# A change to a kernel

A Trainium2 kernel in raw Bass. Each change is traced through the code before it is run; then its result is given, and at the end why.

## The inputs

The reference program's inputs, by name, type and shape:

~~~text
x: float32 [128, 256, 512]
ctx_1024: float32 [128, 256, 512]
L0_xattn_igate_w: float32 [8, 1536]
L0_xattn_igate_b: float32 [8]
L0_xattn_fgate_w: float32 [8, 1536]
L0_xattn_fgate_b: float32 [8]
L0_xattn_out_w: float32 [512]
L0_ffn_kernel: bfloat16 [512, 512]
L0_ffn_input_scale: float32 [1]
L0_ffn_kernel_scale: float32 [1]
L0_ffn_bias: bfloat16 [512]
~~~

## The kernel

This version passes the check below. Parts that the changes do not touch are left out, as marked.

~~~python
import math
from contextlib import ExitStack
import concourse.bass as bass
from concourse import mybir
P = 128
GROUP = 4
RING = 8
X_RING = 4
EARLY = 4
C_RING = 4
FIRST, LAST = -10, 4
ROUNDING = 9
class Batch:
    def __init__(self, k):
        self.k = k
    def __add__(self, d):
        return Batch(self.k + d)
    def __sub__(self, d):
        return Batch(self.k - d)
    def exists(self, batches):
        return 0 <= self.k < batches
    def follows(self, batches):
        return self.k >= batches
    def count(self, each, done, unit=1):
        return each * (self.k // unit) + done
class Step:
    def __init__(self, sem, unit=1):
        self.sem, self.unit = sem, unit
    def of(self, batch):
        return self.sem, batch.count(1, 1, self.unit)
def build_kernel(nc, x, ctx, keys, gate_w, gate_b, out_w, ffn_w, s_in, s_k, bias,
                 c_ident, c_gsel, c_hsel, out):
    f32, bf16, fp8, i32 = mybir.dt.float32, mybir.dt.bfloat16, mybir.dt.float8e4, mybir.dt.int32
    ALU, ACT = mybir.AluOpType, mybir.ActivationFunctionType
    B, S, E = x.shape
    NH = gate_w.shape[3] // 2
    DH = E // NH
    T = S // P
    C = E // P
    F = ffn_w.shape[1]
    R = GROUP * NH
    U = 2
    W = DH + 1
    Q = P // 2
    HEAD = 3 * Q
    EPS, LN_EPS = 1e-6, 1e-5
    Q_SCALE = DH ** -0.5
    TOP = 1e17
    N_SCALE = math.sqrt(LN_EPS * DH)
    WIDE_PIECES = C * S // P
    assert (T, C, U, DH) == (2, 4, 2, 64)
    es = ExitStack()
    with es:
        def sb(name, shape, dt=f32):
            return es.enter_context(nc.sbuf_tensor(name, shape, dt))
        def sem(name):
            return es.enter_context(nc.semaphore(name))
        def step(name):
            return Step(sem(name))
        def scan_step(name):
            return Step(sem(name), GROUP)
# ... lines 62 to 78 left out
        ncs = sb("ncs", [R, S])
        ex = sb("ex", [R, 2 * S])
        top_neg = sb("top_neg", [R, 1])
        am = sb("am", [P, 2, 2 * S])
        facs = sb("facs", [P, 2, GROUP, 4, NH])
        k_w = sb("k_w", [P, E])
        dec = sb("dec", [P, 2, 4, U * HEAD])
# ... lines 86 to 103 left out
        ident = sb("ident", [P, P])
        ident_bf = sb("ident_bf", [P, P], bf16)
        gsel = sb("gsel", [P, GROUP, 2 * R])
        hsel_f = sb("hsel_f", [P, R])
        hsel = sb("hsel", [P, R], bf16)
        hsel_neg = sb("hsel_neg", [P, R], bf16)
        later = sb("later", [P, P], bf16)
        w_gates = sb("w_gates", [P, 3, C, 2 * NH])
        w_x = sb("w_x", [P, C, 32])
        w_c = sb("w_c", [P, C, 32])
        b_if = sb("b_if", [P, 1])
# ... lines 115 to 131 left out
        def banks(name, n):
            return es.enter_context(nc.psum_tensor(name, [P, n, 512], f32))
# ... lines 134 to 147 left out
        scan_consts_in, weights_in = sem("scan_consts_in"), sem("weights_in")
        pool_set, dve_set = sem("pool_set"), sem("dve_set")
# ... lines 150 to 157 left out
        z_abs_set, z_exp_set, z_log_set = scan_step("z_abs_set"), scan_step("z_exp_set"), scan_step("z_log_set")
        z_relu_set, ncs_set, a_set, max_set = (scan_step(n) for n in ("z_relu_set", "ncs_set", "a_set", "max_set"))
        exponents = scan_step("exponents")
        rest_set = [scan_step(f"rest_set{i}") for i in range(2)]
        exps_set, facs_turned, facs_kept = scan_step("exps_set"), scan_step("facs_turned"), scan_step("facs_kept")
        keys_weighed, state_summed, state_kept = step("keys_weighed"), step("state_summed"), step("state_kept")
        args = [step(f"args{q}") for q in range(4)]
# ... lines 165 to 183 left out
        block = es.enter_context(nc.Block())
        def slots(slot, *mode):
            for index in range(FIRST, B + LAST):
                slot(Batch(index), *mode)
# ... lines 188 to 192 left out
        def live(b):
            return b.exists(B)
        def scans(b):
            return b.k % GROUP == 0 and b.exists(B)
        def gate_rows(f, t):
            return slice((2 * t + f) * R, (2 * t + f + 1) * R)
        def heads(ap):
            return ap.rearrange("p (h d) -> p h d", d=DH)
# ... lines 201 to 204 left out
        def head_sums(b):
            return g_sb[:, b.k % 2, :, :, 0:U * W:U * W - 1].rearrange("p t c u -> p (t c) u")
        def factors(b, k):
            return facs[:, b.k // GROUP % 2, b.k % GROUP, k, :]
        def values(b, t):
            return c_sb[:, b.k % C_RING, t, :, 1:1 + U * DH]
        N_FFN_W_SET = ROUNDING * C
        N_POOL_SET, N_FIRST_SET, N_SCAN_SET, N_DVE_SET = 8, 11, 14, 25
        N_WIDE = ROUNDING * WIDE_PIECES
        @block.sync
        def _(sp):
            def rows_of(t, b):
                return t[bass.ds(b.k, 1), :, :].rearrange("o (t p) e -> p (o t) e", p=P)
            def begin_x(b):
                r = b.k % X_RING
                if b.follows(X_RING):
                    sp.wait_ge(*q_normed.of(b - X_RING))
                sp.dma_start(x_sb[:, r, :, :], rows_of(x, b)).then_inc(x_in[r], 16)
            def load_x(b):
# ... lines 224 to 229 left out
            def context(b):
                return ctx[bass.ds(b.k, 1), :, :, :, :].rearrange("o p t c e -> p (o t) c e")
            def load_c(b):
                r = b.k % C_RING
                if b.follows(C_RING):
                    sp.wait_ge(*keys_weighed.of(b - C_RING))
                    sp.wait_ge(*summed[1].of(b - C_RING))
                sp.dma_start(c_sb[:, r, :, :, :], context(b)).then_inc(c_in[r], 16)
            def begin_keys(b):
                r = b.k % RING
                if b.follows(RING):
                    sp.wait_ge(*scored[1].of(b - RING))
                sp.dma_start(kT[:, r, :, :], keys[bass.ds(b.k, 1), :, :, :].rearrange("o p c s -> p (o c) s")).then_inc(keys_in[r], 16)
# ... lines 243 to 245 left out
            def load_first(b):
                r = b.k % 2
                if b.follows(2):
                    sp.wait_ge(*summed[1].of(b - 2))
                for t in range(T):
                    rows = slice(t * Q, (t + 1) * Q)
                    sp.dma_start(c_first[rows, r, t, :, :], context(b)[rows, t, :, :]).then_inc(first_in[r], 16)
            def store(b):
                sp.wait_ge(*out_set[1].of(b))
                sp.dma_start(rows_of(out, b), o_sb[:, b.k % 2, :, :]).then_inc(stored, 16)
            sp.dma_start(w_gates[:, :, :, :], gate_w).then_inc(gate_w_in, 16)
            sp.dma_start(ident[:, :], c_ident).then_inc(gate_w_in, 16)
            for col, s in ((0, s_in), (1, s_k)):
                sp.dma_start(sc[:, col:col + 1], s.partition_broadcast(P)).then_inc(scales_in, 16)
            for index in range(EARLY):
                begin_x(Batch(index))
                begin_keys(Batch(index))
                if index == 0:
                    for t, src in ((b_if, gate_b), (hsel_f, c_hsel)):
                        sp.dma_start(t[:, :], src).then_inc(scan_consts_in, 16)
                    sp.dma_start(gsel[:, :, :], c_gsel).then_inc(scan_consts_in, 16)
            sp.dma_start(w_ffn[:, :, :], ffn_w.rearrange("(c p) f -> p c f", p=P)).then_inc(weights_in, 16)
            sp.dma_start(b_ffn[:, :], bias.partition_broadcast(P)).then_inc(weights_in, 16)
            sp.dma_start(w_out[:, :], out_w.partition_broadcast(P)).then_inc(weights_in, 16)
            sp.wait_ge(pool_set, N_POOL_SET)
            def slot(m):
                if live(m + 10):
                    load_x(m + 10)
                if live(m - 2):
                    load_own(m - 2)
                if live(m + 7):
                    load_keys(m + 7)
                if live(m + 1):
                    load_first(m + 1)
                if live(m + 3):
                    load_c(m + 3)
                if live(m - 3):
                    store(m - 3)
            slots(slot)
            sp.wait_ge(stored, 16 * B)
        @block.tensor
        def _(pe):
# ... lines 288 to 304 left out
            def gates(b):
# ... lines 306 to 309 left out
                for w, src, first in ((w_x, qT, True), (w_c, kT, False)):
                    for c in range(C):
                        last = mm(part_ps[32 * c:32 * c + 32, :], w[:, c, :], src[:, r, c, :],
                                  start=first, stop=not first)
                last.then_inc(gates_summed.sem, 1)
            def scan_rows(b):
                pe.wait_ge(*gates_kept.of(b + (GROUP - 1)))
                if not b.follows(GROUP):
                    pe.wait_ge(scan_consts_in, 48)
                if b.follows(GROUP):
                    pe.wait_ge(*facs_kept.of(b - GROUP))
                for j in range(GROUP):
                    for t in range(T):
                        for f in range(2):
                            last = mm(rows_ps[(2 * t + f) * R:(2 * t + f + 1) * R, :], gsel[:, j, f * R:(f + 1) * R],
                                      g_part[:, j, t * P:(t + 1) * P], start=j == 0, stop=j == GROUP - 1)
                last.then_inc(rows_summed.sem, 1)
            def scan_turn(b):
                pe.wait_ge(*exps_set.of(b))
                pe.sem_inc(pe_passed, 1)
                for i in range(4):
                    last = turn(facs_ps[:, i * R:(i + 1) * R], ex[:, i * P:(i + 1) * P], ident[0:R, 0:R])
                last.then_inc(facs_turned.sem, 1)
            def arg(b, q):
                j, g = b.k % GROUP, b.k // GROUP % 2
                row = j * NH + 2 * U * (q // U) + q % U
                tops = am[:, g, :].bitcast(bf16).rearrange("p (s two) -> p s two", two=2)[:, :, 1]
                mine = hsel[:, row:row + U + 1:U]
                out = arg_ps[:, 0:U * HEAD].rearrange("p (h s n) -> p h s n", h=2, s=3)
                low, high = out[0:Q], out[Q:P]
                if q == 0:
                    pe.wait_ge(*rest_set[1].of(b))
                    if not b.follows(1):
                        pe.wait_ge(dve_set, N_SCAN_SET)
                    if b.follows(1):
                        pe.wait_ge(*decays[3].of(b - 1))
                else:
                    pe.wait_ge(*decays[q - 1].of(b))
                two = mine.unsqueeze(2).unsqueeze(3).broadcast_to([P, 2, 2, Q])
                one = mine.unsqueeze(2).broadcast_to([P, 2, Q])
                mm(low[:, :, 0:2, :], tops[:, 0:Q], two, start=True, stop=False)
                mm(high[:, :, 0::2, :], tops[:, 2 * Q:3 * Q], two, start=True, stop=False)
                mm(low[:, :, 2, :], tops[:, 3 * Q:4 * Q], one, start=False, stop=False)
                mm(high[:, :, 1, :], tops[:, Q:2 * Q], one, start=False, stop=False)
                for h in range(2):
                    neg = hsel_neg[:, row + U * h:row + U * h + 1].broadcast_to([P, Q])
                    mm(low[:, h, 0:2, :], neg, tops[:, S:S + 2 * Q], start=False, stop=False)
                    mm(high[:, h, 0::2, :], neg, tops[:, S + 2 * Q:S + 4 * Q], start=False, stop=False)
                    mm(low[:, h, 2, :], neg, tops[:, S + 3 * Q:S + 4 * Q], start=False, stop=False)
                    mm(high[:, h, 1, :], neg, tops[:, S + Q:S + 2 * Q], start=False, stop=False)
                mm(low[:, :, 0::2, :], ident_bf[:, 0:Q], later[:, 0:Q].unsqueeze(1).unsqueeze(2).broadcast_to([P, 2, 2, Q]),
                   start=False, stop=True)
                mm(high[:, :, 0:2, :], ident_bf[:, Q:P], later[:, Q:P].unsqueeze(1).unsqueeze(2).broadcast_to([P, 2, 2, Q]),
                   start=False, stop=True).then_inc(args[q].sem, 1)
            def scores(b, p):
                r = b.k % RING
                if p:
# ... lines 367 to 483 left out
        def _(act):
# ... lines 485 to 493 left out
            def keep_gates(b):
                act.wait_ge(*gates_summed.of(b))
                if b.follows(GROUP):
                    act.wait_ge(*rows_summed.of(b - GROUP))
                af(g_part[:, b.k % GROUP, :], part_ps, ACT.Copy).then_inc(gates_kept.sem, 1)
            def decay(b, q):
                act.wait_ge(*args[q].of(b))
                if b.follows(2):
                    act.wait_ge(*summed[1].of(b - 2))
                af(dec[:, b.k % 2, q, :], arg_ps[:, 0:U * HEAD], ACT.Exp).then_inc(decays[q].sem, 1)
# ... lines 504 to 508 left out
            def keep_heads(b):
                act.wait_ge(*summed[0].of(b))
                if b.follows(2):
                    act.wait_ge(*h_centred[0].of(b - 2))
                af(tile_heads(b, 0), by_head(work_ps), ACT.Copy)
                af(floors_ps.rearrange("p (t h) -> p t h", t=T), facs[:, b.k // GROUP % 2, b.k % GROUP, 0:T, :],
                   ACT.Copy).then_inc(heads_kept[0].sem, 1)
# ... lines 516 to 520 left out
            def x_rstds(b):
                act.wait_ge(*x_log.of(b))
                if b.follows(2):
                    act.wait_ge(*q_normed.of(b - 2))
                af(r1[:, b.k % 2, :], log1[:, :], ACT.Exp, scale=-0.5, bias=ln_qs[:, :]).then_inc(x_rstd.sem, 1)
# ... lines 526 to 535 left out
            def scan_abs(b):
                act.wait_ge(*rows_summed.of(b))
                if not b.follows(GROUP):
                    act.wait_ge(dve_set, N_SCAN_SET)
                if b.follows(GROUP):
                    act.wait_ge(*ncs_set.of(b - GROUP))
                for t in range(T):
                    rows = gate_rows(1, t)
                    done = af(z_abs[:, t * P:(t + 1) * P], rows_ps[rows, :], ACT.Abs, bias=b_if[rows, :])
                done.then_inc(z_abs_set.sem, 1)
            def scan_relu(b):
                act.wait_ge(*rows_summed.of(b))
                if not b.follows(GROUP):
                    act.wait_ge(dve_set, N_SCAN_SET)
                if b.follows(GROUP):
                    act.wait_ge(*ncs_set.of(b - GROUP))
                for t in range(T):
                    rows = gate_rows(1, t)
                    done = af(z_relu[:, t * P:(t + 1) * P], rows_ps[rows, :], ACT.Relu, bias=b_neg[rows, :], scale=-1.0)
                done.then_inc(z_relu_set.sem, 1)
            def scan_exp(b):
                act.wait_ge(*z_abs_set.of(b))
                af(z_abs[:, :], z_abs[:, :], ACT.Exp, scale=-1.0).then_inc(z_exp_set.sem, 1)
            def scan_log(b):
                act.wait_ge(*z_exp_set.of(b))
                af(z_abs[:, :], z_abs[:, :], ACT.Ln, bias=1.0).then_inc(z_log_set.sem, 1)
            def scan_exps(b):
                g = b.k // GROUP % 2
                a, mx = am[0:R, g, 0:S], am[0:R, g, S:2 * S]
                act.wait_ge(*exponents.of(b))
                af(ex[:, 0:S], ex[:, 0:S], ACT.Exp)
                af(ex[:, S:S + P], mx[:, P:S], ACT.Exp, scale=-1.0, bias=mx[:, P - 1:P])
                af(ex[:, S + P:2 * S], a[:, 0:P], ACT.Exp, bias=top_neg[:, :]).then_inc(exps_set.sem, 1)
            def keep_facs(b):
                act.wait_ge(*facs_turned.of(b))
# ... lines 571 to 615 left out
            def slot(m):
# ... lines 617 to 620 left out
                if scans(m + 4):
                    scan_abs(m + 4)
                    scan_relu(m + 4)
                if scans(m + 2):
                    scan_exps(m + 2)
                if live(m):
                    normaliser_square(m)
# ... lines 628 to 663 left out
                    x_rstds(m + 10)
                if live(m + 2):
                    decay(m + 2, 2)
                if live(m + 8):
                    keep_gates(m + 8)
            slots(slot)
        @block.vector
        def _(dve):
# ... lines 672 to 674 left out
            def setup(ins):
                done[0] += 1
                ins.then_inc(dve_set, 1)
                dve.wait_ge(dve_set, done[0])
# ... lines 679 to 692 left out
            assert done[0] == N_FIRST_SET
            def scan_constants():
                done[0] = N_FIRST_SET
                dve.wait_ge(scan_consts_in, 48)
                setup(ve.tensor_copy(hsel[:, :], hsel_f[:, :]))
                setup(ts(b_neg[:, :], b_if[:, :], -1.0, None, ALU.mult))
                setup(ts(hsel_neg[:, :], hsel_f[:, :], -1.0, None, ALU.mult))
                assert done[0] == N_SCAN_SET
            def ffn_bias():
                done[0] = N_SCAN_SET
                dve.wait_ge(weights_in, 48)
                for part in range(3):
                    setup(ve.memset(b_rows[32 * part:32 * part + 1, :], 1.0))
                setup(ve.reciprocal(s_rec[:, :], s_out[:, :]))
                setup(ts(f_val, b_ffn[:, :], s_rec[:, :], None, ALU.mult))
                setup(ve.tensor_copy(b_high, f_val))
                setup(tt(f_mag, f_val, b_high, ALU.subtract))
                setup(ve.tensor_copy(b_mid, f_mag))
                setup(ve.tensor_copy(b_parts[0:32, :], b_high[0:32, :]))
                setup(ve.tensor_copy(b_parts[32:64, :], b_mid[32:64, :]))
                setup(tt(b_parts[64:96, :], f_mag[64:96, :], b_mid[64:96, :], ALU.subtract))
                assert done[0] == N_DVE_SET
# ... lines 715 to 724 left out
            def ffn_weights(c):
                steps = [0]
                def step(ins):
                    steps[0] += 1
                    ins.then_inc(ffn_w_set, 1)
                    dve.wait_ge(ffn_w_set, c * ROUNDING + steps[0])
                round_e4m3fn(w_ffn[:, c, :], w_ffn[:, c, :], s_inv[:, 1:2], f_val, f_mag, f_tmp, step)
# ... lines 732 to 747 left out
            def norm_scale(b):
                dve.wait_ge(*x_rstd.of(b))
                if b.follows(2):
                    dve.wait_ge(*q_normed.of(b - 2))
                for t in range(T):
                    done = ts(nb1[:, b.k % 2, t:t + 1], mv1[:, b.k % 2, t, 0:1], r1[:, b.k % 2, t:t + 1], -1.0, ALU.mult, ALU.mult)
                done.then_inc(x_shift.sem, 1)
            def matrix(b, p):
                mine = dec[:, b.k % 2, U * p:U * p + U, :]
                dve.wait_ge(*scored[p].of(b))
                dve.wait_ge(*decays[U * p + 1].of(b))
                tt(mine, qk_ps[:, :, 0:U * HEAD], mine, ALU.mult).then_inc(weighted[p].sem, 1)
            def carried(b):
                dve.wait_ge(*crossed.of(b))
                if b.follows(1):
                    dve.wait_ge(*heads_kept[1].of(b - 1))
                fac = factors(b, 2).rearrange("p (h u) -> p u h", u=U)
                tt(carry[:, :, :, :], by_head(work_ps), fac.unsqueeze(3).broadcast_to([P, U, NH // U, W]),
                   ALU.mult).then_inc(carried_over.sem, 1)
            def keep_heads(b):
                dve.wait_ge(*summed[1].of(b))
                if b.follows(2):
                    dve.wait_ge(*h_centred[1].of(b - 2))
                tt(tile_heads(b, 1), by_head(work_ps), carry[:, :, :, :], ALU.add).then_inc(heads_kept[1].sem, 1)
            def normaliser(b):
                dve.wait_ge(*heads_kept[0].of(b))
                dve.wait_ge(*heads_kept[1].of(b))
                stt(h_n0.rearrange("p (c u) -> p c u", u=U), head_sums(b), -1.0, floors_ps.rearrange("p (c u) -> p c u", u=U),
                    ALU.mult, ALU.max).then_inc(n_floored.sem, 1)
# ... lines 777 to 782 left out
            def head_stats(b, t):
                dve.wait_ge(*heads_kept[t].of(b))
                if b.follows(1):
                    dve.wait_ge(*h_centred[t].of(b - 1))
                    dve.wait_ge(*h_var.of(b - 1))
                for c in range(C):
                    first = t * NH + U * c
                    done = ve.bn_stats(bn_h[:, first:first + U, :].rearrange("p u k -> p (u k)"),
                                       g_sb[:, b.k % 2, t, c, 1:1 + U * DH].rearrange("p (u d) -> p d u", u=U))
                done.then_inc(h_stats[t].sem, 1)
            def head_centre(b, t):
                dve.wait_ge(*h_stats[t].of(b))
                if t == 0 and b.follows(2):
                    dve.wait_ge(*out_set[1].of(b - 2))
                mean = bn_h[:, t * NH:(t + 1) * NH, 1].rearrange("p (c u) -> p c u", u=U)
                tt(x1[:, b.k % 2, t, :].rearrange("p (c u d) -> p c u d", c=C, u=U),
                   g_sb[:, b.k % 2, t, :, 1:1 + U * DH].rearrange("p c (u d) -> p c u d", u=U),
                   mean.unsqueeze(3).broadcast_to([P, C, U, DH]), ALU.subtract).then_inc(h_centred[t].sem, 1)
            def mix_stats(b, t):
                dve.wait_ge(*x1_set[t].of(b))
                if t == 0 and b.follows(1):
                    dve.wait_ge(*m_moments.of(b - 1))
                done = ve.bn_stats(bn2[:, t, :], x1[:, b.k % 2, t, :])
                if t == T - 1:
                    done.then_inc(m_stats.sem, 1)
# ... lines 808 to 814 left out
            def mix_scale(b):
                dve.wait_ge(*m_rstd.of(b))
                if b.follows(1):
                    dve.wait_ge(*z_set.of(b - 1))
                for t in range(T):
                    done = ts(nb2[:, t:t + 1], mv2[:, t, 0:1], r2[:, t:t + 1], -1.0, ALU.mult, ALU.mult)
                done.then_inc(m_shift.sem, 1)
            def quantise_wide(b):
                pieces = zq_wide.rearrange("p c s -> p (c s)").rearrange("p (i n) -> p i n", i=WIDE_PIECES)
                z_pieces = zt_ps.rearrange("p (i n) -> p i n", i=WIDE_PIECES)
                steps = [0]
                def step(ins):
                    steps[0] += 1
                    ins.then_inc(wide_steps, 1)
                    if steps[0] < N_WIDE:
                        dve.wait_ge(wide_steps, b.count(N_WIDE, steps[0]))
                dve.wait_ge(*z_quantised.of(b))
                if b.follows(1):
                    dve.wait_ge(wide_steps, b.count(N_WIDE, 0))
                for i in range(WIDE_PIECES):
                    round_e4m3fn(pieces[:, i, :], z_pieces[:, i, :], s_inv[:, 0:1], wide_val,
                                 wide_mag, wide_tmp, step)
            def finish(b, t):
                dve.wait_ge(*y_summed[t].of(b))
                stt(o_sb[:, b.k % 2, t, :], y_ps, s_out[:, :], x1[:, b.k % 2, t, :], ALU.mult,
                    ALU.add).then_inc(out_set[t].sem, 1)
            def scan_sums(b):
                dve.wait_ge(*z_log_set.of(b))
                dve.wait_ge(*z_relu_set.of(b))
                if b.follows(GROUP):
                    dve.wait_ge(*exponents.of(b - GROUP))
                ve.tensor_tensor_scan(ncs[:, :], z_abs[:, :], z_relu[:, :], 0.0, ALU.add,
                                      ALU.add).then_inc(ncs_set.sem, 1)
            def scan_a(b):
                g = b.k // GROUP % 2
                dve.wait_ge(*ncs_set.of(b))
                if b.follows(2 * GROUP):
                    dve.wait_ge(*args[3].of(b - (GROUP + 1)))
                for t in range(T):
                    cols = slice(t * P, (t + 1) * P)
                    done = stt(am[0:R, g, cols], rows_ps[gate_rows(0, t), :], b_if[0:R, :], ncs[:, cols], ALU.add, ALU.add)
                done.then_inc(a_set.sem, 1)
            def scan_max(b):
                g = b.k // GROUP % 2
                a, mx = am[0:R, g, 0:S], am[0:R, g, S:2 * S]
                dve.wait_ge(*a_set.of(b))
                ve.tensor_tensor_scan(mx, a, a, -3.0e38, ALU.max, ALU.max).then_inc(max_set.sem, 1)
            def scan_exponents(b):
                g = b.k // GROUP % 2
                mx = am[0:R, g, S:2 * S]
                dve.wait_ge(*max_set.of(b))
                if b.follows(GROUP):
                    dve.wait_ge(*facs_turned.of(b - GROUP))
                top = am[0:R, g, S + P - 1:S + P]
                ts(top_neg[:, :], top, -1.0, None, ALU.mult)
                tt(ex[:, 0:S], ncs[:, :], mx, ALU.subtract).then_inc(exponents.sem, 1)
            def scan_rest(b, n):
                g = b.k // GROUP % 2
                dve.wait_ge(*(rest_set[0] if n else max_set).of(b))
                if b.follows(2 * GROUP):
                    dve.wait_ge(*args[3].of(b - (GROUP + 1)))
                rows = am[n * R:(n + 1) * R, g, :]
                top = rows.bitcast(bf16).rearrange("p (s two) -> p s two", two=2)[:, :, 1]
                tt(am[(n + 1) * R:(n + 2) * R, g, :], rows, top, ALU.subtract).then_inc(rest_set[n].sem, 1)
            def slot(m, wide_z):
                if m.k == FIRST + 1:
                    scan_constants()
                if m.k == FIRST + 4:
                    ffn_bias()
                if m.k in range(FIRST + 4, FIRST + 4 + C):
                    ffn_weights(m.k - (FIRST + 4))
                if live(m - 1):
                    matrix(m - 1, 1)
                if live(m + 9):
# ... lines 889 to 892 left out
                    finish(m - 4, 1)
                if live(m - 3):
                    mix_stats(m - 3, 1)
                if scans(m + 1):
                    scan_max(m + 1)
                if scans(m + 2):
                    scan_sums(m + 2)
                if live(m - 3):
# ... lines 901 to 908 left out
                    mix_scale(m - 3)
                if live(m - 1):
                    carried(m - 1)
                if scans(m + 1):
                    scan_rest(m + 1, 0)
                if live(m - 2):
                    head_centre(m - 2, 1)
                if live(m):
                    matrix(m, 0)
                if live(m - 1):
                    keep_heads(m - 1)
                    head_stats(m - 1, 0)
                    normaliser(m - 1)
                if scans(m + 1):
                    scan_rest(m + 1, 1)
                if live(m + 8):
                    norm_scale(m + 8)
                if live(m - 1):
# ... lines 927 to 930 left out
                    head_stats(m - 1, 1)
                if scans(m + 2):
                    scan_a(m + 2)
                if live(m - 3) and wide_z:
                    quantise_wide(m - 3)
                if live(m - 3):
                    finish(m - 3, 0)
            slots_by_range(dve, slot)
        @block.gpsimd
        def _(pool):
            pl = nc.gpsimd
            pl.memset(c_first[:, :, :, :, :], 0.0).then_inc(pool_set, 1)
            pl.memset(b_parts[:, :], 0.0).then_inc(pool_set, 1)
            pl.memset(b_rows[:, :], 0.0).then_inc(pool_set, 1)
            pl.memset(w_x[:, :, :], 0.0).then_inc(pool_set, 1)
            pl.memset(am[:, :, :], 0.0).then_inc(pool_set, 1)
            pl.memset(w_c[:, :, :], 0.0).then_inc(pool_set, 1)
            pl.memset(later[:, :], -1e30).then_inc(pool_set, 1)
            pool.wait_ge(pool_set, 7)
            pl.affine_select(out=later[:, :], in_=later[:, :], compare_op=ALU.is_ge, fill=0.0, base=-1,
                             pattern=[[-1, P]], channel_multiplier=1).then_inc(pool_set, 1)
            pool.wait_ge(weights_in, 48)
            def weigh_keys(b):
                pool.wait_ge(*facs_kept.of(b))
                pool.wait_ge(c_in[b.k % C_RING], b.count(16, 16, C_RING))
                if b.follows(1):
                    pool.wait_ge(*state_summed.of(b - 1))
                pl.tensor_tensor(k_w[:, :].rearrange("p (c u d) -> p c u d", c=C, u=U),
                                 values(b, 0).rearrange("p c (u d) -> p c u d", u=U),
                                 factors(b, 3).rearrange("p (c u) -> p c u", u=U).unsqueeze(3).broadcast_to([P, C, U, DH]),
                                 ALU.mult).then_inc(keys_weighed.sem, 1)
            def head_norm(b, t):
                pool.wait_ge(*h_rstd.of(b))
                pool.wait_ge(*h_centred[t].of(b))
                h = heads(x1[:, b.k % 2, t, :])
                pl.tensor_tensor(h, h, h_r[:, t * NH:(t + 1) * NH].unsqueeze(2).broadcast_to([P, NH, DH]), ALU.mult).then_inc(h_normed[t].sem, 1)
            def head_var(b):
                pool.wait_ge(*h_stats[0].of(b))
                pool.wait_ge(*h_stats[1].of(b))
                pool.wait_ge(*n_squared.of(b))
                if b.follows(1):
                    pool.wait_ge(*h_logged.of(b - 1))
                pl.tensor_tensor(h_v[:, :], h_n2[:, :], bn_h[:, :, 2], ALU.add).then_inc(h_var.sem, 1)
            def scale_heads(b, t):
                pool.wait_ge(*h_normed[t].of(b))
                h = x1[:, b.k % 2, t, :]
                pl.tensor_tensor(h, h, w_out[:, :], ALU.mult).then_inc(h_scaled[t].sem, 1)
            def residual(b, t):
                pool.wait_ge(*h_scaled[t].of(b))
                pool.wait_ge(own_in[b.k % 2], b.count(16, 16, 2))
                pl.tensor_tensor(x1[:, b.k % 2, t, :], x1[:, b.k % 2, t, :], o_sb[:, b.k % 2, t, :],
                                 ALU.add).then_inc(x1_set[t].sem, 1)
            def slot(m):
                if live(m + 7):
                    residual(m + 7, 1)
                if live(m + 10):
                    weigh_keys(m + 10)
                if live(m + 8):
                    head_norm(m + 8, 0)
                    scale_heads(m + 8, 0)
                    head_norm(m + 8, 1)
                    scale_heads(m + 8, 1)
                if live(m + 9):
                    head_var(m + 9)
                if live(m + 8):
                    residual(m + 8, 0)
            slots(slot)
def shape_constants(n_heads):
    import numpy as np
    rows = GROUP * n_heads
    ident = np.eye(P, dtype=np.float32)
    gsel = np.zeros((P, GROUP, 2 * rows), np.float32)
    for chunk in range(P // 32):
        for j in range(GROUP):
            for h in range(n_heads):
                gsel[32 * chunk + h, j, j * n_heads + h] = 1
                gsel[32 * chunk + n_heads + h, j, rows + j * n_heads + h] = 1
    hsel = np.zeros((P, rows), np.float32)
    for part in range(3):
        for row in range(rows):
            hsel[part * rows + row, row] = 1
    return {"c_ident": ident, "c_gsel": gsel, "c_hsel": hsel}
def laid_out(ctx):
    import numpy as np
    B, S, E = ctx.shape
    T, C = S // P, E // P
    halves = ctx.reshape(B, T, 2, P // 2, E)
    rows = np.stack([halves[:, 0], halves[:, 1, ::-1]], axis=3)
    ones = np.ones((B, P, T, C, 1), ctx.dtype)
    rows = np.concatenate([ones, rows.reshape(B, P, T, C, P), ones], axis=4)
    columns = ctx.reshape(B, S, C, P).transpose(0, 3, 2, 1)
    return np.ascontiguousarray(rows), np.ascontiguousarray(columns)
def gate_tables(igate_w, igate_b, fgate_w, fgate_b):
    import numpy as np
    both = np.concatenate([igate_w, fgate_w])
    w = both.reshape(both.shape[0], 3, -1, P).transpose(3, 1, 2, 0)
    rows = np.concatenate([np.tile(igate_b, GROUP), np.tile(fgate_b, GROUP)])
    return np.ascontiguousarray(w), np.ascontiguousarray(np.tile(rows, P // rows.size).reshape(P, 1))
GATES = ["igate_w", "igate_b", "fgate_w", "fgate_b"]
INPUTS = ["L0_xattn_out_w", "L0_ffn_kernel", "L0_ffn_input_scale", "L0_ffn_kernel_scale", "L0_ffn_bias"]
def kernel(**inputs):
# ... lines 1032 to 1035 left out
    given = {"x": np.ascontiguousarray(inputs["x"])}
    given["ctx"], given["keys"] = laid_out(inputs["ctx_1024"])
    given["gate_w"], given["gate_b"] = gate_tables(*(inputs[f"L0_xattn_{gate}"] for gate in GATES))
    given.update({name: np.ascontiguousarray(inputs[name]) for name in INPUTS})
    given.update(shape_constants(given["gate_w"].shape[3] // 2))
    arrays, args = {}, []
    for name, a in given.items():
        arrays[f"in_{name}"] = a
        args.append(nc.dram_tensor(f"in_{name}", a.shape, mybir.dt.from_np(a.dtype), kind="ExternalInput").ap())
    args.append(nc.dram_tensor("out_0", given["x"].shape, mybir.dt.float32, kind="ExternalOutput").ap())
# ... lines 1046 to 1049 left out
~~~

## The check

Each version is built for the chip and then run in the instruction-level simulator with its race detector on. The run must end, and the outputs must be finite and agree with the reference within bounds. A version can fail by a data race, a semaphore race, a deadlock, NaN or inf, wrong values, a read of memory that it has not written, or a refusal by the build. The simulator fills memory that was never written with NaN and refuses most reads of bytes that still belong to an earlier tile.

## Change 1, to the kernel above

~~~diff
--- before.py
+++ after.py
@@ -8,7 +8,9 @@
 X_RING = 4
 EARLY = 4
 C_RING = 4
-FIRST, LAST = -10, 4
+FIRST, LAST = -12, 4
+CONSTANTS_AT, WEIGHTS_AT = -9, -6
+PART_RING = 2
 ROUNDING = 9
 class Batch:
     def __init__(self, k):
@@ -29,7 +31,7 @@
     def of(self, batch):
         return self.sem, batch.count(1, 1, self.unit)
 def build_kernel(nc, x, ctx, keys, gate_w, gate_b, out_w, ffn_w, s_in, s_k, bias,
-                 c_ident, c_gsel, c_hsel, out):
+                 c_ident, c_gsel, c_keys, c_queries, out):
     f32, bf16, fp8, i32 = mybir.dt.float32, mybir.dt.bfloat16, mybir.dt.float8e4, mybir.dt.int32
     ALU, ACT = mybir.AluOpType, mybir.ActivationFunctionType
     B, S, E = x.shape
@@ -43,6 +45,13 @@
     W = DH + 1
     Q = P // 2
     HEAD = 3 * Q
+    SPAN = 6 * Q
+    PARTS = 3 * NH
+    KEY_ROWS = slice(Q, Q + PARTS)
+    QUERY_ROWS = slice(Q + PARTS, Q + 2 * PARTS)
+    ROWS = Q + 2 * PARTS
+    OWN = 3 * NH * SPAN + SPAN
+    IMAGE = NH * OWN
     EPS, LN_EPS = 1e-6, 1e-5
     Q_SCALE = DH ** -0.5
     TOP = 1e17
@@ -79,7 +88,13 @@
         ncs = sb("ncs", [R, S])
         ex = sb("ex", [R, 2 * S])
         top_neg = sb("top_neg", [R, 1])
-        am = sb("am", [P, 2, 2 * S])
+        am = sb("am", [R, 2, 2 * S])
+        rest = sb("rest", [R, 2 * S])
+        parts = sb("parts", [R, 3, 2 * S], bf16)
+        arg_keys = sb("arg_keys", [ROWS, PART_RING, S], bf16)
+        arg_queries = sb("arg_queries", [ROWS, PART_RING, NH, SPAN], bf16)
+        key_parts = nc.dram_tensor("key_parts", (2, GROUP, NH, 3, S), bf16).ap()
+        query_parts = nc.dram_tensor("query_parts", (2, GROUP, IMAGE), bf16).ap()
         facs = sb("facs", [P, 2, GROUP, 4, NH])
         k_w = sb("k_w", [P, E])
         dec = sb("dec", [P, 2, 4, U * HEAD])
@@ -104,10 +119,6 @@
         ident = sb("ident", [P, P])
         ident_bf = sb("ident_bf", [P, P], bf16)
         gsel = sb("gsel", [P, GROUP, 2 * R])
-        hsel_f = sb("hsel_f", [P, R])
-        hsel = sb("hsel", [P, R], bf16)
-        hsel_neg = sb("hsel_neg", [P, R], bf16)
-        later = sb("later", [P, P], bf16)
         w_gates = sb("w_gates", [P, 3, C, 2 * NH])
         w_x = sb("w_x", [P, C, 32])
         w_c = sb("w_c", [P, C, 32])
@@ -158,7 +169,9 @@
         z_abs_set, z_exp_set, z_log_set = scan_step("z_abs_set"), scan_step("z_exp_set"), scan_step("z_log_set")
         z_relu_set, ncs_set, a_set, max_set = (scan_step(n) for n in ("z_relu_set", "ncs_set", "a_set", "max_set"))
         exponents = scan_step("exponents")
-        rest_set = [scan_step(f"rest_set{i}") for i in range(2)]
+        high_set, rest_set, middle_set, parts_set = (scan_step(n) for n in ("high_set", "rest_set", "middle_set", "parts_set"))
+        blank_in, parts_stored = sem("blank_in"), sem("parts_stored")
+        parts_in = [sem(f"parts_in{r}") for r in range(PART_RING)]
         exps_set, facs_turned, facs_kept = scan_step("exps_set"), scan_step("facs_turned"), scan_step("facs_kept")
         keys_weighed, state_summed, state_kept = step("keys_weighed"), step("state_summed"), step("state_kept")
         args = [step(f"args{q}") for q in range(4)]
@@ -206,11 +219,17 @@
             return g_sb[:, b.k % 2, :, :, 0:U * W:U * W - 1].rearrange("p t c u -> p (t c) u")
         def factors(b, k):
             return facs[:, b.k // GROUP % 2, b.k % GROUP, k, :]
+        def image(g, j):
+            return query_parts[g, j, 0:PARTS * NH * SPAN].rearrange("(p n) -> p n", p=PARTS)
+        def own_columns(g, at, n):
+            own = query_parts[g, :, :].rearrange("j (h o) -> (j h) o", h=NH)[:, 0:3 * NH * SPAN]
+            return own.rearrange("r (n c) -> r n c", n=3)[:, :, at:at + n]
         def values(b, t):
             return c_sb[:, b.k % C_RING, t, :, 1:1 + U * DH]
         N_FFN_W_SET = ROUNDING * C
-        N_POOL_SET, N_FIRST_SET, N_SCAN_SET, N_DVE_SET = 8, 11, 14, 25
+        N_POOL_SET, N_FIRST_SET, N_SCAN_SET, N_DVE_SET = 5, 11, 12, 23
         N_WIDE = ROUNDING * WIDE_PIECES
+        N_PARTS, N_BLANK = 16 * 4, 16 * (2 * PART_RING + 2)
         @block.sync
         def _(sp):
             def rows_of(t, b):
@@ -250,6 +269,24 @@
                 for t in range(T):
                     rows = slice(t * Q, (t + 1) * Q)
                     sp.dma_start(c_first[rows, r, t, :, :], context(b)[rows, t, :, :]).then_inc(first_in[r], 16)
+            def store_parts(b):
+                g = b.k // GROUP % 2
+                sp.wait_ge(*parts_set.of(b))
+                if b.follows(2 * GROUP):
+                    for last in range(1, PART_RING + 1):
+                        before = b - (GROUP + last)
+                        sp.wait_ge(parts_in[before.k % PART_RING], before.count(32, 32, PART_RING))
+                sp.dma_start(key_parts[g, :, :, :, :].rearrange("j h n s -> (j h) n s"), parts[:, :, 0:S]).then_inc(parts_stored, 16)
+                for to, at, n in ((0, 0, S), (S, Q, Q), (S + Q, 3 * Q, Q)):
+                    sp.dma_start(own_columns(g, to, n), parts[:, :, S + at:S + at + n]).then_inc(parts_stored, 16)
+            def load_parts(b):
+                r, g, j = b.k % PART_RING, b.k // GROUP % 2, b.k % GROUP
+                sp.wait_ge(parts_stored, b.count(N_PARTS, N_PARTS, GROUP))
+                if b.follows(PART_RING):
+                    sp.wait_ge(*args[3].of(b - PART_RING))
+                sp.dma_start(arg_keys[KEY_ROWS, r, :], key_parts[g, j, :, :, :].rearrange("h n s -> (h n) s")).then_inc(parts_in[r], 16)
+                sp.dma_start(arg_queries[QUERY_ROWS, r, :, :].rearrange("p h s -> p (h s)"),
+                             image(g, j)).then_inc(parts_in[r], 16)
             def store(b):
                 sp.wait_ge(*out_set[1].of(b))
                 sp.dma_start(rows_of(out, b), o_sb[:, b.k % 2, :, :]).then_inc(stored, 16)
@@ -261,9 +298,15 @@
                 begin_x(Batch(index))
                 begin_keys(Batch(index))
                 if index == 0:
-                    for t, src in ((b_if, gate_b), (hsel_f, c_hsel)):
-                        sp.dma_start(t[:, :], src).then_inc(scan_consts_in, 16)
+                    sp.dma_start(b_if[:, :], gate_b).then_inc(scan_consts_in, 16)
                     sp.dma_start(gsel[:, :, :], c_gsel).then_inc(scan_consts_in, 16)
+            for r in range(PART_RING):
+                sp.dma_start(arg_keys[:, r, :], c_keys).then_inc(blank_in, 16)
+                sp.dma_start(arg_queries[:, r, :, :].rearrange("p h s -> p (h s)"), c_queries).then_inc(blank_in, 16)
+            for g in range(2):
+                sp.dma_start(query_parts[g, :, 0:PARTS * NH * SPAN],
+                             c_queries[QUERY_ROWS, :].rearrange("p n -> (p n)").unsqueeze(0).broadcast_to([GROUP, PARTS * NH * SPAN])).then_inc(blank_in, 16)
+            sp.wait_ge(blank_in, N_BLANK)
             sp.dma_start(w_ffn[:, :, :], ffn_w.rearrange("(c p) f -> p c f", p=P)).then_inc(weights_in, 16)
             sp.dma_start(b_ffn[:, :], bias.partition_broadcast(P)).then_inc(weights_in, 16)
             sp.dma_start(w_out[:, :], out_w.partition_broadcast(P)).then_inc(weights_in, 16)
@@ -279,6 +322,10 @@
                     load_first(m + 1)
                 if live(m + 3):
                     load_c(m + 3)
+                if live(m + 1):
+                    load_parts(m + 1)
+                if scans(m + 2):
+                    store_parts(m + 2)
                 if live(m - 3):
                     store(m - 3)
             slots(slot)
@@ -315,7 +362,7 @@
             def scan_rows(b):
                 pe.wait_ge(*gates_kept.of(b + (GROUP - 1)))
                 if not b.follows(GROUP):
-                    pe.wait_ge(scan_consts_in, 48)
+                    pe.wait_ge(scan_consts_in, 32)
                 if b.follows(GROUP):
                     pe.wait_ge(*facs_kept.of(b - GROUP))
                 for j in range(GROUP):
@@ -331,36 +378,22 @@
                     last = turn(facs_ps[:, i * R:(i + 1) * R], ex[:, i * P:(i + 1) * P], ident[0:R, 0:R])
                 last.then_inc(facs_turned.sem, 1)
             def arg(b, q):
-                j, g = b.k % GROUP, b.k // GROUP % 2
-                row = j * NH + 2 * U * (q // U) + q % U
-                tops = am[:, g, :].bitcast(bf16).rearrange("p (s two) -> p s two", two=2)[:, :, 1]
-                mine = hsel[:, row:row + U + 1:U]
+                r = b.k % PART_RING
+                first = 2 * U * (q // U) + q % U
+                mine = slice(first, first + U + 1, U)
                 out = arg_ps[:, 0:U * HEAD].rearrange("p (h s n) -> p h s n", h=2, s=3)
                 low, high = out[0:Q], out[Q:P]
                 if q == 0:
-                    pe.wait_ge(*rest_set[1].of(b))
-                    if not b.follows(1):
-                        pe.wait_ge(dve_set, N_SCAN_SET)
+                    pe.wait_ge(parts_in[r], b.count(32, 32, PART_RING))
                     if b.follows(1):
                         pe.wait_ge(*decays[3].of(b - 1))
                 else:
                     pe.wait_ge(*decays[q - 1].of(b))
-                two = mine.unsqueeze(2).unsqueeze(3).broadcast_to([P, 2, 2, Q])
-                one = mine.unsqueeze(2).broadcast_to([P, 2, Q])
-                mm(low[:, :, 0:2, :], tops[:, 0:Q], two, start=True, stop=False)
-                mm(high[:, :, 0::2, :], tops[:, 2 * Q:3 * Q], two, start=True, stop=False)
-                mm(low[:, :, 2, :], tops[:, 3 * Q:4 * Q], one, start=False, stop=False)
-                mm(high[:, :, 1, :], tops[:, Q:2 * Q], one, start=False, stop=False)
-                for h in range(2):
-                    neg = hsel_neg[:, row + U * h:row + U * h + 1].broadcast_to([P, Q])
-                    mm(low[:, h, 0:2, :], neg, tops[:, S:S + 2 * Q], start=False, stop=False)
-                    mm(high[:, h, 0::2, :], neg, tops[:, S + 2 * Q:S + 4 * Q], start=False, stop=False)
-                    mm(low[:, h, 2, :], neg, tops[:, S + 3 * Q:S + 4 * Q], start=False, stop=False)
-                    mm(high[:, h, 1, :], neg, tops[:, S + Q:S + 2 * Q], start=False, stop=False)
-                mm(low[:, :, 0::2, :], ident_bf[:, 0:Q], later[:, 0:Q].unsqueeze(1).unsqueeze(2).broadcast_to([P, 2, 2, Q]),
-                   start=False, stop=True)
-                mm(high[:, :, 0:2, :], ident_bf[:, Q:P], later[:, Q:P].unsqueeze(1).unsqueeze(2).broadcast_to([P, 2, 2, Q]),
-                   start=False, stop=True).then_inc(args[q].sem, 1)
+                tops = arg_queries[:, r, mine, :].rearrange("p h (s n) -> p h s n", n=Q)
+                mm(low[:, :, 0:2, :], arg_keys[:, r, 0:Q], tops[:, :, 0:2, :], start=True, stop=True)
+                mm(high[:, :, 0::2, :], arg_keys[:, r, 2 * Q:3 * Q], tops[:, :, 2:4, :], start=True, stop=True)
+                mm(low[:, :, 2, :], arg_keys[:, r, 3 * Q:4 * Q], tops[:, :, 5, :], start=True, stop=True)
+                mm(high[:, :, 1, :], arg_keys[:, r, Q:2 * Q], tops[:, :, 4, :], start=True, stop=True).then_inc(args[q].sem, 1)
             def scores(b, p):
                 r = b.k % RING
                 if p:
@@ -559,6 +592,14 @@
             def scan_log(b):
                 act.wait_ge(*z_exp_set.of(b))
                 af(z_abs[:, :], z_abs[:, :], ACT.Ln, bias=1.0).then_inc(z_log_set.sem, 1)
+            def parts_high(b):
+                act.wait_ge(*max_set.of(b))
+                if b.follows(GROUP):
+                    act.wait_ge(parts_stored, b.count(N_PARTS, 0, GROUP))
+                af(parts[:, 0, :], am[:, b.k // GROUP % 2, :], ACT.Copy).then_inc(high_set.sem, 1)
+            def parts_middle(b):
+                act.wait_ge(*rest_set.of(b))
+                af(parts[:, 1, :], rest[:, :], ACT.Copy).then_inc(middle_set.sem, 1)
             def scan_exps(b):
                 g = b.k // GROUP % 2
                 a, mx = am[0:R, g, 0:S], am[0:R, g, S:2 * S]
@@ -621,6 +662,8 @@
                 if scans(m + 4):
                     scan_abs(m + 4)
                     scan_relu(m + 4)
+                if scans(m + 3):
+                    parts_high(m + 3)
                 if scans(m + 2):
                     scan_exps(m + 2)
                 if live(m):
@@ -664,6 +707,8 @@
                     x_rstds(m + 10)
                 if live(m + 2):
                     decay(m + 2, 2)
+                if scans(m + 3):
+                    parts_middle(m + 3)
                 if live(m + 8):
                     keep_gates(m + 8)
             slots(slot)
@@ -693,10 +738,8 @@
             assert done[0] == N_FIRST_SET
             def scan_constants():
                 done[0] = N_FIRST_SET
-                dve.wait_ge(scan_consts_in, 48)
-                setup(ve.tensor_copy(hsel[:, :], hsel_f[:, :]))
+                dve.wait_ge(scan_consts_in, 32)
                 setup(ts(b_neg[:, :], b_if[:, :], -1.0, None, ALU.mult))
-                setup(ts(hsel_neg[:, :], hsel_f[:, :], -1.0, None, ALU.mult))
                 assert done[0] == N_SCAN_SET
             def ffn_bias():
                 done[0] = N_SCAN_SET
@@ -849,7 +892,8 @@
                 g = b.k // GROUP % 2
                 dve.wait_ge(*ncs_set.of(b))
                 if b.follows(2 * GROUP):
-                    dve.wait_ge(*args[3].of(b - (GROUP + 1)))
+                    dve.wait_ge(*rest_set.of(b - 2 * GROUP))
+                    dve.wait_ge(*exps_set.of(b - 2 * GROUP))
                 for t in range(T):
                     cols = slice(t * P, (t + 1) * P)
                     done = stt(am[0:R, g, cols], rows_ps[gate_rows(0, t), :], b_if[0:R, :], ncs[:, cols], ALU.add, ALU.add)
@@ -868,21 +912,13 @@
                 top = am[0:R, g, S + P - 1:S + P]
                 ts(top_neg[:, :], top, -1.0, None, ALU.mult)
                 tt(ex[:, 0:S], ncs[:, :], mx, ALU.subtract).then_inc(exponents.sem, 1)
-            def scan_rest(b, n):
-                g = b.k // GROUP % 2
-                dve.wait_ge(*(rest_set[0] if n else max_set).of(b))
-                if b.follows(2 * GROUP):
-                    dve.wait_ge(*args[3].of(b - (GROUP + 1)))
-                rows = am[n * R:(n + 1) * R, g, :]
-                top = rows.bitcast(bf16).rearrange("p (s two) -> p s two", two=2)[:, :, 1]
-                tt(am[(n + 1) * R:(n + 2) * R, g, :], rows, top, ALU.subtract).then_inc(rest_set[n].sem, 1)
             def slot(m, wide_z):
-                if m.k == FIRST + 1:
+                if m.k == CONSTANTS_AT:
                     scan_constants()
-                if m.k == FIRST + 4:
+                if m.k == WEIGHTS_AT:
                     ffn_bias()
-                if m.k in range(FIRST + 4, FIRST + 4 + C):
-                    ffn_weights(m.k - (FIRST + 4))
+                if m.k in range(WEIGHTS_AT, WEIGHTS_AT + C):
+                    ffn_weights(m.k - WEIGHTS_AT)
                 if live(m - 1):
                     matrix(m - 1, 1)
                 if live(m + 9):
@@ -893,8 +929,6 @@
                     finish(m - 4, 1)
                 if live(m - 3):
                     mix_stats(m - 3, 1)
-                if scans(m + 1):
-                    scan_max(m + 1)
                 if scans(m + 2):
                     scan_sums(m + 2)
                 if live(m - 3):
@@ -909,8 +943,6 @@
                     mix_scale(m - 3)
                 if live(m - 1):
                     carried(m - 1)
-                if scans(m + 1):
-                    scan_rest(m + 1, 0)
                 if live(m - 2):
                     head_centre(m - 2, 1)
                 if live(m):
@@ -919,8 +951,6 @@
                     keep_heads(m - 1)
                     head_stats(m - 1, 0)
                     normaliser(m - 1)
-                if scans(m + 1):
-                    scan_rest(m + 1, 1)
                 if live(m + 8):
                     norm_scale(m + 8)
                 if live(m - 1):
@@ -931,6 +961,7 @@
                     head_stats(m - 1, 1)
                 if scans(m + 2):
                     scan_a(m + 2)
+                    scan_max(m + 2)
                 if live(m - 3) and wide_z:
                     quantise_wide(m - 3)
                 if live(m - 3):
@@ -943,12 +974,7 @@
             pl.memset(b_parts[:, :], 0.0).then_inc(pool_set, 1)
             pl.memset(b_rows[:, :], 0.0).then_inc(pool_set, 1)
             pl.memset(w_x[:, :, :], 0.0).then_inc(pool_set, 1)
-            pl.memset(am[:, :, :], 0.0).then_inc(pool_set, 1)
             pl.memset(w_c[:, :, :], 0.0).then_inc(pool_set, 1)
-            pl.memset(later[:, :], -1e30).then_inc(pool_set, 1)
-            pool.wait_ge(pool_set, 7)
-            pl.affine_select(out=later[:, :], in_=later[:, :], compare_op=ALU.is_ge, fill=0.0, base=-1,
-                             pattern=[[-1, P]], channel_multiplier=1).then_inc(pool_set, 1)
             pool.wait_ge(weights_in, 48)
             def weigh_keys(b):
                 pool.wait_ge(*facs_kept.of(b))
@@ -959,6 +985,14 @@
                                  values(b, 0).rearrange("p c (u d) -> p c u d", u=U),
                                  factors(b, 3).rearrange("p (c u) -> p c u", u=U).unsqueeze(3).broadcast_to([P, C, U, DH]),
                                  ALU.mult).then_inc(keys_weighed.sem, 1)
+            def scan_rest(b):
+                pool.wait_ge(*high_set.of(b))
+                if b.follows(GROUP):
+                    pool.wait_ge(*parts_set.of(b - GROUP))
+                pl.tensor_tensor(rest[:, :], am[:, b.k // GROUP % 2, :], parts[:, 0, :], ALU.subtract).then_inc(rest_set.sem, 1)
+            def parts_low(b):
+                pool.wait_ge(*middle_set.of(b))
+                pl.tensor_tensor(parts[:, 2, :], rest[:, :], parts[:, 1, :], ALU.subtract).then_inc(parts_set.sem, 1)
             def head_norm(b, t):
                 pool.wait_ge(*h_rstd.of(b))
                 pool.wait_ge(*h_centred[t].of(b))
@@ -990,12 +1024,16 @@
                     scale_heads(m + 8, 0)
                     head_norm(m + 8, 1)
                     scale_heads(m + 8, 1)
+                if scans(m + 11):
+                    scan_rest(m + 11)
                 if live(m + 9):
                     head_var(m + 9)
                 if live(m + 8):
                     residual(m + 8, 0)
+                if scans(m + 11):
+                    parts_low(m + 11)
             slots(slot)
-def shape_constants(n_heads):
+def shape_constants(n_heads, half):
     import numpy as np
     rows = GROUP * n_heads
     ident = np.eye(P, dtype=np.float32)
@@ -1005,11 +1043,18 @@
             for h in range(n_heads):
                 gsel[32 * chunk + h, j, j * n_heads + h] = 1
                 gsel[32 * chunk + n_heads + h, j, rows + j * n_heads + h] = 1
-    hsel = np.zeros((P, rows), np.float32)
-    for part in range(3):
-        for row in range(rows):
-            hsel[part * rows + row, row] = 1
-    return {"c_ident": ident, "c_gsel": gsel, "c_hsel": hsel}
+    block, parts = P // 2, 3 * n_heads
+    own = np.repeat(np.eye(n_heads, dtype=np.float32), 3, axis=0)
+    earlier = np.where(np.arange(block)[:, None] > np.arange(block)[None, :], np.float32(-1e30), np.float32(0))
+    keys = np.zeros((block + 2 * parts, 4, block), np.float32)
+    keys[:block] = np.eye(block, dtype=np.float32)[:, None, :]
+    keys[block + parts:] = -1
+    queries = np.zeros((block + 2 * parts, n_heads, 6, block), np.float32)
+    for masked in (0, 2, 4, 5):
+        queries[:block, :, masked, :] = earlier[:, None, :]
+    queries[block:block + parts] = own[:, :, None, None]
+    return {"c_ident": ident, "c_gsel": gsel, "c_keys": keys.reshape(-1, 4 * block).astype(half),
+            "c_queries": queries.reshape(block + 2 * parts, -1).astype(half)}
 def laid_out(ctx):
     import numpy as np
     B, S, E = ctx.shape
@@ -1037,7 +1082,7 @@
     given["ctx"], given["keys"] = laid_out(inputs["ctx_1024"])
     given["gate_w"], given["gate_b"] = gate_tables(*(inputs[f"L0_xattn_{gate}"] for gate in GATES))
     given.update({name: np.ascontiguousarray(inputs[name]) for name in INPUTS})
-    given.update(shape_constants(given["gate_w"].shape[3] // 2))
+    given.update(shape_constants(given["gate_w"].shape[3] // 2, given["L0_ffn_kernel"].dtype))
     arrays, args = {}, []
     for name, a in given.items():
         arrays[f"in_{name}"] = a
~~~

### Trace

1. Hunks in order.
   - Constants: `FIRST` goes from -10 to -12; `CONSTANTS_AT`, `WEIGHTS_AT` and `PART_RING = 2` are new.
   - Sizes: with E = 512, NH = 8, R = 32: PARTS 24, SPAN 384, KEY_ROWS 64:88, QUERY_ROWS 88:112, ROWS 112, OWN 9600, IMAGE 76800.
   - Buffers: `am` shrinks to R rows; `rest`, `parts`, `arg_keys`, `arg_queries` are new in SBUF, `key_parts` and `query_parts` in DRAM; `hsel*` and `later` go.
   - Semaphores: `high_set`, `rest_set`, `middle_set`, `parts_set`, `blank_in`, `parts_stored`, `parts_in[2]`. Set-up counts become 5, 11, 12, 23.
   - SP: blank loads, `load_parts(m + 1)`, `store_parts(m + 2)`.
   - PE: `arg` becomes four matmuls into `arg_ps`.
   - ACT: `parts_high(m + 3)`, `parts_middle(m + 3)`.
   - DVE: `scan_max` moves beside `scan_a`; both `scan_rest` calls leave.
   - Pool: two memsets and the select leave; `scan_rest(m + 11)` and `parts_low(m + 11)` arrive.
   - Host: `c_keys` and `c_queries` replace `c_hsel`.

2. Counts. Pool now has `c_first`, `b_parts`, `b_rows`, `w_x`, `w_c`: 5. DVE scan set-up is one step, 11 + 1 = 12, then three memsets and eight more, 23. `scan_consts_in` gets `b_if` and `gsel`: 32, as waited. `blank_in` gets 2·2 + 2 = 6 DMAs, 96 = `N_BLANK`. `parts_stored` gets one key store and three query stores, 64 = `N_PARTS`. `CONSTANTS_AT` -9 and `WEIGHTS_AT` -6 equal the old FIRST + 1 and FIRST + 4. All agree.

3. Do the DRAM indices land correctly? In the image, row 3h + n and head column h start at (3h + n)·3072 + 384h = 9600h + 3072n. `own_columns` addresses h·OWN + n·3072: the same. For h = 7, n = 2 the span ends at 67200 + 6144 + 384 = 73728, exactly the image's end. The zero blocks of other heads come from the blank loads, and `sp.wait_ge(blank_in, N_BLANK)` precedes every store and load. The reads are of written bytes.

4. Does the new `arg` compute the same exponent? Key rows 64:88 hold the parts of `a` and meet `own`; rows 88:112 hold -1 and meet the parts of `mx`; rows 0:64 are an identity that picks `earlier`. Spans 0..3 are mx blocks 0..3, spans 4 and 5 are blocks 1 and 3, with masks on 0, 2, 4, 5. Low takes s = 0, 1 from spans 0, 1 and s = 2 from span 5; high takes s = 0, 2 from spans 2, 3 and s = 1 from span 4. The old masks were low s = 0, 2 and high s = 0, 1: identical. The old `later` kept -1e30 where p > i, as `earlier` does. The head pairs for q = 0..3 are {0,2}, {1,3}, {4,6}, {5,7}, unchanged.

5. Two `start=True` matmuls hit each quadrant of one bank. Does the second spoil the first? The Trainium skill's PSUM page says that `first_mm` clears bits and not data, and that the hazard is a later accumulating matmul. Every one of these is also `stop=True` and none accumulates, so the first result stays readable.

6. Operands. Pool works on `am`, `parts` and `rest`, all SBUF, so the PSUM ban is not touched. DMAs reach partitions through dim 0. removed So no cast is asked for. The SBUF total cannot be formed; growth is roughly 18 KiB per partition (rest 2, parts 3, keys 1, queries 12, less small tables).

7. Reuse of the parts ring. For b = 8 `store_parts` waits for the loads of batches 3 and 2, the last readers of slot g = 0. The same SP queue has already waited `args[3]` of those batches in `load_parts(5)` and `load_parts(4)`, so those counts cannot be met by mixed increments. `parts_high(4)` waits `parts_stored` ≥ 64, the stores of group 0, before `parts` is overwritten. Those orders close.

8. Can the new chain complete, given the in-order queues? Links for a scanning batch b: ACT `parts_high` → Pool `scan_rest` → ACT `parts_middle` → Pool `parts_low` → SP `store_parts`. Slot numbers belong to each engine's own loop, so only order within a queue counts.
   - SP, slot m: `load_own(m - 2)` comes early; `store_parts(m + 2)`, late, begins with `sp.wait_ge(*parts_set.of(b))`. So `store_parts(b)` is in SP slot b - 2, and `load_own(b - 3)` is in SP slot b - 1, behind it.
   - Pool, slot m: `residual(m + 8, 0)` precedes `parts_low(m + 11)`. With b = m + 11 the residual is for batch b - 3.
   - `residual` begins its work only after `pool.wait_ge(own_in[b.k % 2], b.count(16, 16, 2))`.

9. First trip, b = 0. Pool slot -11: `residual(-3, 0)` is not live, so `parts_low(0)` is reached after `middle_set`. SP slot -2 stores group 0. No blockage here.

10. Second trip, b = 4. Pool slot -7 runs `residual(0, 1)`, `weigh_keys(3)`, head work for batch 1, `scan_rest(4)`, `head_var(2)`, `residual(1, 0)`, `parts_low(4)`. `residual(1, 0)` waits `own_in[1]` ≥ 16·(1 // 2) + 16 = 16. SP slot 2 runs `load_own(0)`, then `load_parts(3)`, then `store_parts(4)`, which waits `parts_set` ≥ 2. `load_own(1)` is in SP slot 3. SP therefore waits for `parts_low(4)`; Pool cannot pass `residual(1, 0)` to reach it; and that waits for `load_own(1)`, behind SP's own wait.

11. Could something else raise `own_in[1]`? The body of `load_own` is left out. The printed SP prologue calls only `begin_x` and `begin_keys` for the first four batches, which raise `x_in` and `keys_in`. The slot's single call is `load_own(m - 2)`. `own_in[0]` from batch 0 is another semaphore. Could `parts_set` reach 2 otherwise? Only `parts_low` increments it, once per group. Neither escape exists in the printed lines.

12. Does the cycle depend on timing? Both waits sit in program order on one queue each, SP and Pool, and the skipped increments never come. Any run with B above 4 meets it, and the input list gives B = 128. The placing of `load_parts(b)` behind `load_first(b)`'s wait for `summed[1]` of b - 2 also ties PE's `arg(b, 0)` to that sum; PE's slot is left out, so nothing is claimed there.

13. Weighing. The data layout, counts, masks and ring reuse hold. The cycle SP `store_parts(4)` → Pool `parts_low(4)` → `residual(1, 0)` → SP `load_own(1)` is certain on every schedule. It leaves no way for the run to end. A build refusal over space is possible but not shown. The forecast is a deadlock at the second scan group.

Verdict before the run: it deadlocks (chance of passing: 4 in 100).

### Result

The version deadlocked.

~~~text
DeadlockException: Deadlock detected!
simulate(): machine quiescent with 5 timeline(s) still parked — deadlock:
  Core 0: PL waits for DVE, DVE waits for SP, SP waits for PL.
  The program has branches, so an instruction said to be still to come may never run.
  Core 0: PL is stuck at I-93092 (EventSemaphore, just before kernel.py:1007): h_stats1 (Sem188) is 2 and must be >= 3. DVE I-84159 (BNStats, kernel.py:833) would add 1, but comes 6 instructions after I-84151, where DVE is stuck; 125 more instructions would add to it.
  Core 0: DVE is stuck at I-84151 (EventSemaphore, just before kernel.py:781): x_in1 (Sem101) is 48 and must be >= 64. SP I-149 (DMACopy, kernel.py:241) would add 16, but comes 4 instructions after I-144, where SP is stuck; 28 more instructions would add to it.
  Core 0: SP is stuck at I-144 (DMACopy, kernel.py:279): parts_set (Sem152) is 1 and must be >= 2. PL I-93098 (TensorTensor, kernel.py:995) would add 1, but comes 4 instructions after I-93092, where PL is stuck; 30 more instructions would add to it.
  Core 0: ACT is stuck at I-47702 (EventSemaphore, just before kernel.py:626): h_var (Sem184) is 2 and must be >= 3. PL I-93093 (TensorTensor, kernel.py:1007) would add 1, but comes 1 instruction after I-93092, where PL is stuck; 125 more instructions would add to it.
  Core 0: PE is stuck at I-25699 (EventSemaphore, just before kernel.py:393): parts_in0 (Sem155) is 64 and must be >= 96. SP I-161 (DMACopy, kernel.py:287) would add 16, but comes 12 instructions after I-144, where SP is stuck; 123 more instructions would add to it.
~~~

## Trying a fix

Step 10 places SP and Pool rightly, but Pool stops earlier, at `head_var(2)`. PL's `h_stats1` is 2 of 3. That is `head_stats(2, 1)`, in DVE slot 3, behind a wait for `x_in1` at 64; 16·(13 // 4) + 16 = 64, so it is batch 13. `load_x(13)` is in SP slot 3. SP is parked in slot 2, in `store_parts(4)`, with `parts_set` 1 of 2; `parts_low(4)` stands behind PL's wait. PE's `parts_in0` (96, batch 4) and ACT's `h_var` only follow. The change's `store_parts(m + 2)` starts it. With the other queues' order kept, SP must issue both `load_x(13)` and step 10's `load_own(1)` before that wait. Storing in slot b - 1, just before `load_parts(b)`, serves both; moving `parts_low` ahead of `residual` would still leave it behind `head_var`.

~~~diff
--- before.py
+++ after.py
@@ -323,8 +323,8 @@
                 if live(m + 3):
                     load_c(m + 3)
+                if scans(m + 1):
+                    store_parts(m + 1)
                 if live(m + 1):
                     load_parts(m + 1)
-                if scans(m + 2):
-                    store_parts(m + 2)
                 if live(m - 3):
                     store(m - 3)
~~~

SP slot 3 now issues `load_x(13)` and `load_own(1)` before waiting for `parts_low(4)`, and the store still precedes its first load. Counts and space stay the same. PE and ACT were parked beyond the work that `head_var(2)` and `residual(1, 0)` need, so batch 4 should pass. The risk is a later cycle through left-out PE or ACT order, now that the store and `load_parts(4)` share a slot, or a hidden race in later groups. A pass is likelier than not. Chance of passing: 76 in 100.

The patched version passed the check.

The run confirms that the patch cures the deadlock: SP's slot 3 loads now go out before the wait for `parts_low(4)`, and the later groups showed no second fault; it was not run on a chip. No wait was added and none loosened. What it gives up is the lead of one SP slot that a group's store had over its first `load_parts`. The DVE wait for `x_in1` and the body of `load_x` are in left-out lines; their part in the cycle is read from the message.

## Why change 1 failed

The deciding rule comes from the code and the message: a queue blocked in a wait issues nothing behind it. Before the change SP had no part in this path: `arg` waited for `rest_set[1]`, which DVE raised from `am` in SBUF, so no printed SP wait ahead of `load_own(1)` in slots 2 and 3 called for the parts of batch 4's group. Some SP loads did stand behind earlier scan results: `load_c` waits for `keys_weighed`, which follows `facs_kept`. The Trainium skill's hang page lists unsatisfiable semaphore waits among the causes of hangs, so a chip would hang too (not run).

The trace in hindsight. Steps 8 and 10 decided it. The link that step 10 named, `residual(1, 0)` to `load_own(1)`, is a second cycle from the same placement; step 10 listed `head_var(2)` without asking what it waits for.

Step 12's "Any run with B above 4 meets it" holds for the deadlock but not for the link named: this run stopped before `residual(1, 0)`. Step 13 repeats that link as the cause. The 1 + 1 + 30 increments of `parts_set` give 32 groups, and the 2 + 1 + 125 of `h_var` give B = 128.

The counts in step 2 and the offsets in step 3 recount correctly. Build and space in step 6 are settled: the program was built, and the patched version passes. Step 11 rested partly on the left-out `load_own`. The patched version has neither cycle.

To carry over. When a wait on another engine is added to a queue, for a store or for anything else, list what the queue issues behind it and check whether the producer's queue, directly or through other engines, needs any of it before it signals.
